# A change to a kernel

A Trainium2 kernel in raw Bass. Each change is traced through the code before it is run; then its result is given, and at the end why.

## The inputs

The reference program's inputs, by name, type and shape:

~~~text
x: float32 [8, 512, 256]
cond_1024: float32 [8, 256]
L0_cond_router_w: float32 [8, 256]
L0_cond_router_t_w: float32 [8, 256]
L0_cond_router_bias: float32 [8]
L0_cond_sw1: float32 [512, 256]
L0_cond_sw3: float32 [512, 256]
L0_cond_sw2: float32 [256, 512]
L0_cond_rw1: float32 [8, 128, 256]
L0_cond_rw2: float32 [8, 256, 128]
L1_cond_W1: float32 [256, 256]
L1_cond_b1: float32 [256]
L1_cond_W2: float32 [256, 256]
L1_cond_b2: float32 [256]
L2_cond_base_up: float32 [256, 256]
L2_cond_base_down: float32 [256, 256]
L2_cond_ln_gamma: float32 [256]
L2_cond_ln_beta: float32 [256]
L2_cond_W1: float32 [256, 256]
L2_cond_bias1: float32 [256]
L2_cond_W2: float32 [256, 8192]
L2_cond_bias2: float32 [8192]
L3_cond_Wxz: float32 [256, 256]
L3_cond_bxz: float32 [256]
L3_cond_Whz: float32 [256, 256]
L3_cond_bhz: float32 [256]
L3_cond_Wxr: float32 [256, 256]
L3_cond_bxr: float32 [256]
L3_cond_Whr: float32 [256, 256]
L3_cond_bhr: float32 [256]
L3_cond_Wxh: float32 [256, 256]
L3_cond_bxh: float32 [256]
L3_cond_Whh: float32 [256, 256]
L3_cond_bhh: float32 [256]
L3_cond_Whq: float32 [256, 256]
L3_cond_bhq: float32 [256]
~~~

## The kernel

This version passes the check below. Parts that the changes do not touch are left out, as marked.

~~~python
from contextlib import ExitStack
import numpy as np
import concourse.bass as bass
from concourse import mybir
ALU = mybir.AluOpType
ACT = mybir.ActivationFunctionType
F32 = mybir.dt.float32
BF16 = mybir.dt.bfloat16
F16 = mybir.dt.float16
U32 = mybir.dt.uint32
AX_X = mybir.AxisListType.X
AX_XY = mybir.AxisListType.XY
P = 128
B, T, D = 8, 512, 256
KC = D // P
TOK = P
STEPS = TOK // B
BLOCKS = T // STEPS
HS = 512
EXPERTS, HR = 8, 128
RANK = 8
BR = B * RANK
ADAPT = 4 * RANK * D
HPARTS = 2
W_TOP, S_TOP = 14, 12
X_TOP, F_TOP = 14, 14
PARTS = ((0, 0), (0, 1), (1, 0))
SW1, SW3, RW1 = 0, HS, 2 * HS
X_RUN = 4 * KC * len(PARTS)
Y_RUN = KC * KC * len(PARTS)
TURN = 7
WARM = 7
WARM_CN, WARM_SHARED, WARM_GATED = 1, 4, 4
GATE_OPS = 13
QUADS = P // 32
EARLY = 12 * B
Z, R, H = range(3)
PAIRS = ((2, 1), (3, 0))
SPAN = 32
EPS_GATE, EPS_LN = 1e-9, 1e-5
LEAST_PEAK = 2.0 ** -40
EXPONENT_BITS = 0x7F800000
def count(m, per, extra=0):
    return m[0] * (2 * per) + ((m[1] + 1) * per + extra)
def pair_count(m, per):
    return m[0] * per + (m[1] // 2 + 1) * per
def step_count(m, s):
    return m[0] * (2 * STEPS) + (m[1] * STEPS + s + 1)
def fitted(m, per=1):
    return (m[1] - 1) * per
def token_start(m):
    return m[0] * (2 * TOK) + m[1] * TOK
def build(nc, a, out, gates_dram):
    with ExitStack() as ctx:
        def sb(name, shape, dt=F32):
            return ctx.enter_context(nc.sbuf_tensor(name, shape, dt))
        def ps(name, shape=(P, 512), dt=F32):
            return ctx.enter_context(nc.psum_tensor(name, list(shape), dt))
        def sem(name):
            return ctx.enter_context(nc.semaphore(name))
# ... lines 61 to 80 left out
        whp = sb("whp", [P, HPARTS, 3, KC, D], F16)
# ... lines 82 to 104 left out
        xt = sb("xt", [P, 2, KC, TOK])
# ... lines 106 to 127 left out
        gates = sb("gates", [P, QUADS, EXPERTS, 32])
        comb_rows = sb("comb_rows", [P, 32])
# ... lines 130 to 183 left out
        def flat(t):
            return t.rearrange("p k b a -> p (k b a)")
        def before(par, s):
            return (par, s - 1) if s else (1 - par, STEPS - 1)
# ... lines 188 to 190 left out
        z_ps = [t[:, :].rearrange("p (a k t) -> p a k t", a=HPARTS, k=KC) for t in gate_z]
# ... lines 192 to 206 left out
        x_in = [sem("x_in0"), sem("x_in1")]
# ... lines 208 to 217 left out
        rows_ready = sem("rows_ready")
        w_scaled = sem("w_scaled")
        bits_set = sem("bits_set")
        comb_out = sem("comb_out")
        l0w3_in, l0o_in, own_in = (sem(n) for n in ("l0w3_in", "l0o_in", "own_in"))
        gates_in = sem("gates_in")
# ... lines 224 to 226 left out
        upw_hi, upw_done, xsum_done, xsum16_done, xtot_done, xpow_done, xfit_done, undo_done, xhi_done, xlo_done = (
            sem(n) for n in ("upw_hi", "upw_done", "xsum_done", "xsum16_done", "xtot_done", "xpow_done", "xfit_done",
                             "undo_done", "xhi_done", "xlo_done"))
# ... lines 230 to 249 left out
        def blocks(body):
            for b in range(BLOCKS):
                body((0, b), b % 2, b > 0, b < BLOCKS - 1, b < BLOCKS - 2, b < BLOCKS - 3)
        def filling(m, s):
            b, at = divmod(m[1] * STEPS + s - TURN, STEPS)
            return (0, b), b % 2, at, b > 0, 0 <= b < BLOCKS - 1, b < BLOCKS - 2, b < BLOCKS - 3
        def later(m, d):
            return (m[0], m[1] + d)
        @block.sync
        def _(sp):
            def load_x(m, par):
                at = token_start(m)
                sp.dma_start(xt[:, par], a["xT"][:, :, at:at + TOK]).then_inc(x_in[par], 16)
            def load_aw2(i):
                columns = slice(i * RANK * D, (i + 1) * RANK * D)
                sp.dma_start(aw2[:, :, columns], a["aw2"][:, :, columns]).then_inc(ad2_in[i], 16)
# ... lines 266 to 283 left out
            sp.dma_start(up[:], a["up"]).then_inc(up_in, 16)
            sp.dma_start(wx[:, R], a["wx"][R]).then_inc(wxr_in, 16)
            sp.dma_start(wx[:, Z], a["wx"][Z]).then_inc(wxz_in, 16)
            sp.dma_start(wx[:, H], a["wx"][H]).then_inc(wxh_in, 16)
            sp.dma_start(wq[:], a["wq"]).then_inc(wq_in, 16)
            def store(m):
                at = token_start(m)
                sp.wait_ge(out_done, count(m, 1))
                sp.dma_start(out[:, :, at:at + TOK], osb[:]).then_inc(stored, 16)
            def spread_gates(r):
                sp.wait_ge(rows_ready, r)
                sp.wait_ge(gates_in, 16 * (r - 1))
                sp.dma_start(gates_dram, comb_rows[:]).then_inc(comb_out, 16)
                sp.wait_ge(comb_out, 16 * r)
                sp.wait_ge(ge47_done, r)
                sp.wait_ge(ge03_done, r)
                sp.dma_start(gates[:], gates_dram.rearrange("(q e) j -> q e j", q=QUADS)[:, 0:EXPERTS]
                             .partition_broadcast(P)).then_inc(gates_in, 16)
            def body(m, par, has_y, has_l23, has_l0, has_router):
                if m[1] == 0:
                    spread_gates(2)
                if has_router:
                    sp.wait_ge(x1_done, count(later(m, 1), KC))
                    load_x(later(m, 3), 1 - par)
                if has_y:
                    store(later(m, -1))
                if has_router:
                    spread_gates(m[1] + 3)
            blocks(body)
            at = token_start((0, BLOCKS - 1))
# ... lines 314 to 319 left out
        def _(pool):
# ... lines 321 to 325 left out
            def exp_scores(m):
                pool.wait_ge(score_in, count(m, 1))
                pool.tensor_tensor(expn[:], euler[:], score[:], ALU.pow).then_inc(score_exp, 1)
            def fit_sum(m):
                pool.wait_ge(xsum_done, fitted(m))
                pool.tensor_scalar(xsum16[:], xsum[:], LEAST_PEAK, None, ALU.max).then_inc(xsum16_done, 1)
            def fit_back(m, par):
                pool.wait_ge(xpow_done, fitted(m))
                pool.tensor_scalar(undo[:, par, 1:2], xpow[:], fback[:], None, ALU.mult).then_inc(undo_done, 1)
                pool.wait_ge(undo_done, fitted(m, 3) - 2)
                pool.tensor_scalar(undo[:, par, 0:1], undo[:, par, 1:2], 0.5, None, ALU.mult).then_inc(undo_done, 1)
                pool.tensor_tensor(undo[:, par, 2:3], undo[:, par, 1:2], undo[:, par, 1:2], ALU.mult).then_inc(undo_done, 1)
# ... lines 338 to 344 left out
            pool.wait_ge(w_scaled, 6)
            pool.tensor_tensor(whp[:, 1], wrest[:], whp[:, 0], ALU.subtract).then_inc(split_w, 1)
            fit_sum((0, 2))
            pool.wait_ge(scales_done, 2)
            fit_back((0, 2), 0)
            pool.wait_ge(qsum_done, 1)
            pool.tensor_scalar(qsum16[:], qsum[:], LEAST_PEAK, None, ALU.max).then_inc(qsum16_done, 1)
            def body(m, par, has_y, has_l23, has_l0, has_router):
                if has_router:
                    fit_sum(later(m, 3))
                    exp_scores(later(m, 3))
                    fit_back(later(m, 3), 1 - par)
            blocks(body)
        @block.tensor
        def _(pe):
            def mm(o, w, x, start, stop):
                return pe.matmul(o, w, x, start=start, stop=stop, skip_group_check=True)
            def mm_loaded(o, w, x, start, stop):
                return pe.add_instruction(mybir.InstMatmult(
                    start_tensor_calc=start, stop_tensor_calc=stop, tile_size=(P, P), tile_position=(0, 0),
                    bass_skip_group_check=True, ldweights=False, name=nc.get_next_instruction_name(),
                    engine=mybir.EngineType.PE, ins=[pe.lower_ap(x), pe.lower_ap(w, for_matmul_weights=True)],
                    outs=[pe.lower_ap(o)]))
            def scores(m, par, slot=0):
                pe.wait_ge(x_in[par], pair_count(m, 16))
                for k in range(KC):
                    i = mm(score_ps[slot], xt[:, par, k], rw[:, k], k == 0, k == KC - 1)
                return i
            def up_chunks(ps_, w, par, chunks, done, last):
                for c in chunks:
                    for k in range(KC):
                        i = mm(ps_[:, c % 4 * TOK:(c % 4 + 1) * TOK], w[:, k, c * P:(c + 1) * P], xt[:, par, k],
                               k == 0, k == KC - 1)
                if last:
                    i.then_inc(done, 1)
            def x_products(m2, par, lo, hi):
                for n in range(lo, hi):
                    run, at = divmod(n, X_RUN)
                    c, at = divmod(at, KC * len(PARTS))
                    k, part = divmod(at, len(PARTS))
                    wpart, xpart = PARTS[part]
                    p_, base, done = ((A1, SW1, a1_done), (A3, SW3, a3_done), (E47, RW1 + HS, ex47_done),
                                      (A1, RW1, ex03_done))[run]
                    if n == 0:
                        if m2[1] == 2:
                            pe.wait_ge(upw_done, 4)
                        pe.wait_ge(xlo_done, fitted(m2))
                    if n == 3 * X_RUN:
                        pe.wait_ge(sa_done, count(m2, 1))
                    i = mm(p_[:, c * TOK:(c + 1) * TOK], upw[:, wpart, k, base + c * P:base + (c + 1) * P],
                           x16[:, par, xpart, k], at == 0, at == KC * len(PARTS) - 1)
                    if n % X_RUN == X_RUN - 1:
                        i.then_inc(done, 1)
                return i
            def sum_x(m, slot=0):
                pe.wait_ge(xsum16_done, fitted(m))
                mm(xsum_ps[slot], ones16[:], xsum16[:], True, True).then_inc(xtot_done, 1)
            def sum_q():
                pe.wait_ge(qsum16_done, 1)
                mm(qsum_ps, ones16[:], qsum16[:], True, True).then_inc(qtot_done, 1)
            def l0_out(half, kind, chunks, start=False, done=None):
                for n, c in enumerate(chunks):
                    w = sw2 if kind == "s" else rw2
                    g = gs[:, c * TOK:(c + 1) * TOK] if kind == "s" else ge[:, c // 4, c % 4 * TOK:(c % 4 + 1) * TOK]
                    i = mm(l0_ps[:, half], w[:, c, half * P:(half + 1) * P], g, start and n == 0, False)
                if done is not None:
                    i.then_inc(done, 1)
            def mid_base(m, halves_=range(KC)):
                for half in halves_:
                    for k in range(KC):
                        if half == 0:
                            pe.wait_ge(x2_done, count(m, KC, k + 1 - KC))
                        mm(mid_ps[:, half], down[:, k, half * P:(half + 1) * P], x2[:, k],
                           half == 0 and k == 0, False)
            def low_in_rank(x, start=False):
                for k in range(KC):
                    i = mm(low_ps, a2b1[:, k], x[:, k], start and k == 0, k == KC - 1)
                return i
            def mid_low(m):
                pe.wait_ge(um_done, count(m, 1))
                for half in range(KC):
                    i = mm(mid_ps[:, half], low[:, 1, half * P:(half + 1) * P], um[:], False, True)
                i.then_inc(mid_done, 1)
            def up_base(m, halves_=range(KC), start=False):
                for half in halves_:
                    for k in range(KC):
                        i = mm(mid_ps[:, half], up[:, k, half * P:(half + 1) * P], g2[:, k],
                           start and half == 0 and k == 0, False)
                return i
            def up_low(m):
                pe.wait_ge(vm_done, count(m, 1))
                for half in range(KC):
                    i = mm(mid_ps[:, half], low[:, 1, half * P:(half + 1) * P], vm[:], False, True)
                i.then_inc(l2_done, 1)
            def project_part(par, lo, hi):
                for n in range(lo, hi):
                    at, k = divmod(n, KC)
                    g, half = (R, Z, H)[at // KC], at % KC
                    o = z_ps[par][:, 0, half] if g == Z else rh_ps[par][:, g - 1, half]
                    i = mm(o, wx[:, g, k, half * P:(half + 1) * P], x3[:, par, k], False, False)
                return i
            def y_products(m, par, lo, hi):
                if m[1] == 0 and lo == 0:
                    pe.wait_ge(wq_low, KC)
                for n in range(lo, hi):
                    half, at = divmod(n, KC * len(PARTS))
                    k, part = divmod(at, len(PARTS))
                    wpart, spart = PARTS[part]
                    i = mm(y_ps[:, half].rearrange("p (s b) -> p s b", b=B), wqp[:, wpart, k, half * P:(half + 1) * P],
                           state[:, par, :, k, :, 1 - spart], at == 0, at == KC * len(PARTS) - 1)
                if hi == Y_RUN:
                    i.then_inc(y_done, 1)
            def last_y(lo, hi):
                at = slice(lo * B, hi * B)
                for n, (wpart, spart) in enumerate(((0, 0), (1, 0), (0, 1))):
                    if spart == 1:
                        pe.wait_ge(st_low, STEPS * (BLOCKS - 1) + hi + 1)
                    for half in range(KC):
                        for k in range(KC):
                            i = mm(y_ps[:, half, at].rearrange("p (s b) -> p s b", b=B),
                                   wqp[:, wpart, k, half * P:(half + 1) * P], state[:, 1, lo:hi, k, :, 1 - spart],
                                   n == 0 and half == 0 and k == 0, n == 2 and k == KC - 1)
                i.then_inc(y_done, 1)
            def load_first(g, wpart):
                pe.ldweights(whp[:, wpart, g, 0, 0:P])
            def recur(p_, g, wpart, view, part, last=None, loaded=False):
                for half in range(KC):
                    for k in range(KC):
                        put = mm_loaded if loaded and half == 0 and k == 0 else mm
                        i = put(p_[:, half], whp[:, wpart, g, k, half * P:(half + 1) * P], view[:, k, part], False,
                               last is not None)
                if last is not None:
                    i.then_inc(last, 1)
            def update_gate(par, now, old):
                for wpart in range(HPARTS):
                    for half in range(KC):
                        for k in range(KC):
                            i = mm(z_ps[par][:, :, half, now].rearrange("p a c -> p c a"), whp[:, wpart, Z, k, half * P:(half + 1) * P],
                                   old[:, k], False, wpart == HPARTS - 1)
                return i
            def first_reset_gate():
                pr = rh_ps[0][:, 0, :, 0:B]
                parts = state[:, 1, STEPS - 1].rearrange("p k b a -> p k a b")
                pe.wait_ge(st_hi, 1)
                pe.wait_ge(st_low, 1)
                pe.wait_ge(split_w, 1)
                pe.wait_ge(seeded, 1)
                recur(pr, R, 0, parts, 1)
                recur(pr, R, 1, parts, 1)
                recur(pr, R, 0, parts, 0)
            def first_step():
                experts_03_chunk((0, 1), 1, 0)
                pe.wait_ge(x3_done, 1)
                pe.wait_ge(wx_scaled, 1)
                project_part(0, 0, 4).then_inc(r_done, 1)
                pe.wait_ge(wx_scaled, 2)
                pe.wait_ge(seeded, 2)
                project_part(0, 4, 8)
                update_gate(0, slice(0, B), state[:, 1, STEPS - 1]).then_inc(z_done, 1)
                pe.wait_ge(wx_scaled, 3)
                pe.wait_ge(rg_done, 1)
                project_part(0, 8, 12)
            def step(m, par, s):
# ... lines 508 to 511 left out
                now = slice(s * B, (s + 1) * B)
                pr = rh_ps[par][:, 0, :, now]
                bp, bs = before(par, s)
                old = state[:, bp, bs]
                parts = old.rearrange("p k b a -> p k a b")
                load_first(R, 0)
                pe.wait_ge(st_hi, n)
                recur(pr, R, 0, parts, 1, loaded=True)
                recur(pr, R, 1, parts, 1)
                load_first(R, 0)
                pe.wait_ge(st_low, n)
                recur(pr, R, 0, parts, 0, r_done, loaded=True)
                update_gate(par, now, old).then_inc(z_done, 1)
            def step_end(m, par, s):
                n = step_count(m, s)
                ph = rh_ps[par][:, 1, :, s * B:(s + 1) * B]
                load_first(H, 0)
                pe.wait_ge(rh_hi, n)
                recur(ph, H, 0, rhp, 0, loaded=True)
                recur(ph, H, 1, rhp, 0)
                load_first(H, 0)
                pe.wait_ge(rh_low, n)
                recur(ph, H, 0, rhp, 1, h_done, loaded=True)
            def set_bits(t):
                return mm(t[:, :], zeros[:, 0:P], zeros[:], True, True)
            def keep_busy(times):
                for n in range(times):
                    mm(A1[:, :], zeros[:, 0:P], zeros[:], True, True)
            def experts_03_chunk(m, par, c):
                if c == 0:
                    pe.wait_ge(sa_done, count(m, 1))
                    pe.wait_ge(xpow_done, 1)
                up_chunks(A1, rw1, par, range(c, c + 1), ex03_done, c == 3)
            def between_z_h(m, par, s, has_y, has_l23, has_l0, has_router):
                m1, m2 = later(m, 1), later(m, 2)
                q = 1 - par
                if has_y and s == 0:
                    y_products(later(m, -1), q, 0, 9)
                if has_l0:
                    if m[1] < 0 and s == 10:
                        experts_03_chunk(m2, par, 2)
                    if m[1] >= 0:
                        for at, lo, hi in ((1, 11, 20), (9, 52, 61), (10, 75, 84)):
                            if s == at:
                                x_products(m2, par, lo, hi)
                    if s == 11:
                        if has_router:
                            pe.wait_ge(xpow_done, fitted(later(m, 3)))
                        pe.wait_ge(gs_done, count(m2, 1))
                        l0_out(0, "s", (0, 1), start=True)
                    if s == 12:
                        l0_out(1, "s", (1, 2))
                    if s == 13:
                        l0_out(0, "r", (6, 7))
                    if s == 14:
                        l0_out(1, "r", (6, 7))
                        pe.wait_ge(ge03_done, count(m2, 1))
                    if s == 15:
                        l0_out(0, "r", (3,))
                        l0_out(1, "r", (0,))
                if has_l23:
                    if s == 2:
                        mid_base(m1, (1,))
                    if s == 3:
                        mid_low(m1)
                    if s == 4:
                        pe.wait_ge(g2_done, count(m1, 1))
                        low_in_rank(g2, start=True)
                    if s == 5:
                        pe.wait_ge(vm_done, count(m1, 1))
                        up_base(m1, (1,))
                    if s == 7:
                        project_part(q, 3, 5)
                    if s == 8:
                        project_part(q, 8, 10)
                if has_router and s == 6:
                    scores(later(m, 3), 1 - par).then_inc(scores_done, 1)
                if m[1] == BLOCKS - 2 and (s in (1, 6) or s > 8) or m[1] == BLOCKS - 1 and s > 0:
                    keep_busy(2)
            def between_steps(m, par, s, has_y, has_l23, has_l0, has_router):
                m1, m2 = later(m, 1), later(m, 2)
                q = 1 - par
                if has_y and s == 0:
                    y_products(later(m, -1), q, 9, Y_RUN)
                if has_l0:
                    if m[1] < 0 and s in (9, 10):
                        experts_03_chunk(m2, par, 2 * (s - 9) + 1)
                    if m[1] >= 0:
                        for at, lo, hi in ((0, 0, 11), (1, 20, 24), (2, 24, 28), (3, 28, 42), (4, 42, 46), (5, 46, 48),
                                           (8, 48, 52), (9, 61, 75), (10, 84, 96)):
                            if s == at:
                                x_products(m2, par, lo, hi)
                    if s == 11:
                        l0_out(0, "s", (2, 3))
                        l0_out(1, "s", (0,))
                    if s == 12:
                        l0_out(1, "s", (3,))
                        pe.wait_ge(ge47_done, count(m2, 1))
                        l0_out(0, "r", (4, 5))
                    if s == 13:
                        l0_out(1, "r", (4, 5))
                    if s == 14:
                        l0_out(0, "r", (0, 1, 2))
                    if s == 15:
                        l0_out(1, "r", (1, 2, 3), done=l0_done)
                        if m[1] < 0:
                            sum_q()
                if has_l23:
                    if s == 1:
                        mid_base(m1, (0,))
                    if s == 2:
                        low_in_rank(x2).then_inc(u_done, 1)
                    if s == 4:
                        up_base(m1, (0,)).then_inc(v_done, 1)
                    if s == 5:
                        up_low(m1)
                    if s == 6:
                        pe.wait_ge(x3_done, count(m1, 1))
                        pe.wait_ge(seeded, 2 * (m1[1] + 1))
                        project_part(q, 0, 3)
                    if s == 7:
                        if has_router:
                            sum_x(later(m, 3))
                        project_part(q, 5, 8)
                    if s == 8:
                        project_part(q, 10, 12)
                if m[1] == BLOCKS - 2 and (s > 8 or s in (3,)) or m[1] == BLOCKS - 1 and s > 0 and s != 5:
                    keep_busy(3)
                if m[1] == BLOCKS - 1 and s == 5:
                    pe.wait_ge(ysb_done, BLOCKS - 1)
                    last_y(0, EARLY // B)
                if m[1] == BLOCKS - 2 and s in (0, 5, 8):
                    keep_busy(1)
            def body(m, par, has_y, has_l23, has_l0, has_router):
                for s in range(STEPS):
                    step(m, par, s)
                    between_z_h(*filling(m, s))
                    step_end(m, par, s)
                    between_steps(*filling(m, s))
            def shared_up(m, par):
                pe.wait_ge(l0w_in, 16)
                up_chunks(A1, sw1, par, range(4), a1_done, True)
            def gated_up(m, par):
                pe.wait_ge(l0w3_in, 16)
                up_chunks(A3, sw3, par, range(4), a3_done, True)
            def experts_47(m, par):
                pe.wait_ge(l0r_in, 16)
                up_chunks(E47, rw1, par, range(4, 8), ex47_done, True)
            def experts_03(m, par):
                pe.wait_ge(sa_done, count(m, 1))
                up_chunks(A1, rw1, par, range(0, 4), ex03_done, True)
            def spread(m):
                pe.wait_ge(gating, count(m, GATE_OPS))
                for group in (1, 0):
                    for e in range(4):
                        i = mm(spread_ps[group][:, e * TOK:(e + 1) * TOK],
                               comb[:, 4 * group + e:4 * group + e + 1].to_broadcast([P, P]), ident[:], True, True)
                    i.then_inc(spread_done, 1)
            def out_shared(m):
                pe.wait_ge(gs_done, count(m, 1))
                pe.wait_ge(l0o_in, 32)
                l0_out(0, "s", (0, 1, 2, 3), start=True)
                l0_out(1, "s", (0, 1, 2, 3))
            def out_47(m):
                pe.wait_ge(ge47_done, count(m, 1))
                l0_out(0, "r", (4, 5, 6, 7))
                l0_out(1, "r", (4, 5, 6, 7))
            def out_03(m):
                pe.wait_ge(ge03_done, count(m, 1))
                l0_out(0, "r", (0, 1, 2, 3))
                l0_out(1, "r", (0, 1, 2, 3), done=l0_done)
            def adapt(p, part):
                slot = PAIRS[p][part]
                pe.wait_ge(ad2_in[slot], 16)
                for r in range(2):
                    shift = SPAN - B - (2 * part + r) * B
                    for k in range(KC):
                        for t in range(QUADS):
                            at = (slot * RANK + 2 * t + r) * D
                            i = mm(pair_ps[p][t * SPAN:(t + 1) * SPAN], ah[:, k, shift:shift + SPAN],
                                   aw2[:, k, at:at + D], part == 0 and r == 0 and k == 0, part == 1 and r == 1 and k == KC - 1)
                i.then_inc(adapt_pe, 1)
            m0, m1 = (0, 0), (0, 1)
            def warm(times):
                for n in range(times):
                    mm(gate_rh[0][:, :], zeros[:, 0:P], zeros[:], True, True)
# ... lines 698 to 703 left out
            i.then_inc(setup_pe, 1)
            scores(m0, 0).then_inc(scores_done, 1)
            warm(WARM_CN)
            pe.wait_ge(ident_in, 16)
# ... lines 708 to 715 left out
            gated_up(m0, 0)
            scores(m1, 1, 1).then_inc(scores_done, 1)
            pe.wait_ge(l1_in, 16)
            for half in range(KC):
# ... lines 720 to 743 left out
            for k in range(KC):
                i = mm(score_ps[0], xahead[:, k], rw[:, k], k == 0, k == KC - 1)
            i.then_inc(scores_done, 1)
            out_03(m0)
            set_bits(gate_rh[1])
# ... lines 749 to 769 left out
            low_in_rank(x2).then_inc(u_done, 1)
            set_bits(gate_rh[0]).then_inc(bits_set, 1)
            up_chunks(E47, rw1, 1, range(5, 6), ex47_done, False)
            pe.wait_ge(sa_done, 2)
            sum_x((0, 2), 1)
            adapt(1, 0)
            up_chunks(E47, rw1, 1, range(6, 8), ex47_done, True)
            pe.wait_ge(low_dve, 2)
            mid_low(m0)
            pe.wait_ge(g2_done, 1)
            pe.wait_ge(gs_done, 2)
            for k in range(KC):
                i = mm(A3[:, 0:TOK], a2b1[:, k], g2[:, k], k == 0, k == KC - 1)
            i.then_inc(v_done, 1)
            adapt(1, 1)
            pe.wait_ge(up_in, 16)
            up_base(m0, start=True)
            pe.wait_ge(vm_done, 1)
            pe.wait_ge(low_dve, 3)
            up_low(m0)
            set_bits(gate_z[0]).then_inc(bits_set, 1)
            first_reset_gate()
            pe.wait_ge(x_in[0], 32)
            blocks(body)
            pe.wait_ge(ysb_done, BLOCKS)
            pe.wait_ge(st_hi, STEPS * BLOCKS + 1)
            last_y(EARLY // B, STEPS)
        @block.scalar
        def _(act):
            def func(o, i, f, **kw):
                return act.activation(o, i, f, **kw)
            def tanh_a1(m, scale=0.5):
                act.wait_ge(a1_done, count(m, 1))
                func(sig1[:], A1[:, :], ACT.Tanh, scale=scale).then_inc(a1_sig, 1)
            def gelu_experts(m, group, p_, ready, done, scale=1.0):
                act.wait_ge(ready, count(m, 1))
                func(pe_e[:, group], p_[:, :], ACT.Gelu, scale=scale).then_inc(done, 1)
            def sum_sizes(m, x):
                func(spent[:], x, ACT.Abs, accum_out=xsum[:]).then_inc(xsum_done, 1)
            def split_x(m, par):
                act.wait_ge(xfit_done, fitted(m))
                func(x16[:, par, 0], xt[:, par], ACT.Copy, scale=xfit[:]).then_inc(xhi_done, 1)
            def out_rows(m, hi=TOK):
                act.wait_ge(y_done, count(m, 1))
                for half in range(KC):
                    i = func(ysb[:, half, 0:hi], y_ps[:, half, 0:hi], ACT.Identity, scale=yscale[:],
                             bias=bq[:, half:half + 1])
                i.then_inc(ysb_done, 1)
            def last_x3():
                act.wait_ge(x3_done, BLOCKS)
                for half in range(KC):
                    i = func(x3b[:, half], x3[:, 1, half, EARLY:TOK], ACT.Identity, bias=bq[:, half:half + 1])
                i.then_inc(x3b_done, 1)
            def gelu_mid(m):
                act.wait_ge(mid_done, count(m, 1))
                func(g2[:], mid_ps, ACT.Gelu).then_inc(g2_done, 1)
            def after(m, par, s, has_y, has_l23, has_l0, has_router):
                m1, m2 = later(m, 1), later(m, 2)
                q = 1 - par
# ... lines 829 to 849 left out
                if has_l0 and m[1] >= 0:
                    if s == 2:
                        act.wait_ge(undo_done, fitted(m2, 3))
                        tanh_a1(m2, undo[:, 1 - q, 0:1])
                    if s == 10:
# ... lines 855 to 859 left out
                if has_router and s == 5:
                    act.wait_ge(x_in[q], pair_count(later(m, 3), 16))
                    sum_sizes(later(m, 3), xt[:, q])
                if has_router and s == 9:
                    split_x(later(m, 3), q)
            def split_q(k):
                if k == 0:
                    act.wait_ge(qfit_done, 2)
                func(wqp[:, 0, k], wq[:, k], ACT.Copy, scale=qfit[:]).then_inc(wq_hi, 1)
            def seed_rh(par):
                func(gate_rh[par][:, :].rearrange("p (a t) -> p a t", a=4), seed[:, 0:2].rearrange("p g k -> p (g k)").unsqueeze(2).to_broadcast([P, 4, TOK]),
                     ACT.Copy).then_inc(seeded, 1)
            def seed_z(par):
                func(gate_z[par][:, :].rearrange("p (a t) -> p a t", a=4), seed[:, 2:4].rearrange("p g k -> p (g k)").unsqueeze(2).to_broadcast([P, 4, TOK]),
                     ACT.Copy).then_inc(seeded, 1)
            tanh_scale = [act.alloc_register(f"tanh_scale{g}") for g in range(3)]
            def body(m, par, has_y, has_l23, has_l0, has_router):
                for s in range(STEPS):
                    n = step_count(m, s)
                    now = slice(s * B, (s + 1) * B)
                    act.wait_ge(r_done, n)
                    func(rg[:], rh_ps[par][:, 0, :, now], ACT.Tanh, scale=tanh_scale[R]).then_inc(rg_done, 1)
                    bp, bs = before(par, s)
                    act.wait_ge(st_all, n)
                    func(halves[:, bp, :, bs * B:(bs + 1) * B], hist[:, bp, bs, :, :, 1], ACT.Copy, scale=0.5).then_inc(half_done, 1)
                    act.wait_ge(zsum_done, n)
                    func(zg[:], zsum[:], ACT.Tanh, scale=tanh_scale[Z]).then_inc(zg_done, 1)
                    act.wait_ge(h_done, n)
                    func(hin[:, :, :, 0], rh_ps[par][:, 1, :, now], ACT.Tanh, scale=tanh_scale[H]).then_inc(ht_done, 1)
                    after(*filling(m, s))
            act.dma_start(rtw[:], a["rtw"]).then_inc(l0_in, 16)
            act.dma_start(rw[:], a["rw"]).then_inc(l0_in, 16)
            act.dma_start(rbias[:], a["rbias"].partition_broadcast(P)).then_inc(const_in, 16)
            act.dma_start(iota[:], a["iota"]).then_inc(const_in, 16)
            act.dma_start(xt[:, 1], a["xT"][:, :, TOK:2 * TOK]).then_inc(x_in[1], 16)
            act.dma_start(lnab[:], a["lnab"]).then_inc(lnab_in, 16)
            act.dma_start(bx[:], a["bx"]).then_inc(bias_in, 16)
            act.dma_start(bh[:], a["bh"]).then_inc(bias_in, 16)
            act.dma_start(bq[:], a["bq"]).then_inc(bq_in, 16)
            act.dma_start(own[:], a["own"]).then_inc(own_in, 16)
            act.dma_start(xahead[:], a["xT"][:, :, 2 * TOK:3 * TOK]).then_inc(ahead_in, 16)
            act.dma_start(abias[:], a["abias"]).then_inc(abias_in, 16)
            m0, m1 = (0, 0), (0, 1)
# ... lines 903 to 906 left out
            gelu_experts(m0, 0, A1, ex03_done, pe03_done)
            act.wait_ge(rows_ready, 1)
            act.dma_start(gates_dram, comb_rows[:]).then_inc(comb_out, 16)
            act.wait_ge(setup_dve, 8)
            func(l1sig[:], l1pre[:], ACT.Tanh, scale=0.5).then_inc(setup_act, 1)
            act.wait_ge(lnab_in, 16)
            act.wait_ge(setup_pe, 5)
            act.wait_ge(zeroed, 1)
            for half in range(KC):
                i = func(ah[:, half, SPAN - B:SPAN], gate_z[0][:, half * B:(half + 1) * B], ACT.Gelu,
                         bias=lnab[:, 2, half:half + 1])
            i.then_inc(setup_act, 1)
            act.wait_ge(x1_done, KC)
            act.dma_start(xt[:, 0], a["xT"][:, :, 2 * TOK:3 * TOK]).then_inc(x_in[0], 16)
            tanh_a1(m1)
            act.wait_ge(scales_done, 1)
            for g in range(3):
                func(wrest[:, g], wh[:, g], ACT.Copy, scale=wscale[:, g:g + 1]).then_inc(w_scaled, 1)
            act.wait_ge(comb_out, 16)
            act.dma_start(gates[:], gates_dram.rearrange("(q e) j -> q e j", q=QUADS)[:, 0:EXPERTS]
                          .partition_broadcast(P)).then_inc(gates_in, 16)
            for g in range(3):
                func(whp[:, 0, g], wh[:, g], ACT.Copy, scale=wscale[:, g:g + 1]).then_inc(w_scaled, 1)
            act.wait_ge(scales_done, 2)
            func(upw[:, 0, :, SW1:SW1 + HS], sw1[:], ACT.Copy, scale=fscale[:]).then_inc(upw_hi, 1)
            func(upw[:, 0, :, SW3:SW3 + HS], sw3[:], ACT.Copy, scale=fscale[:]).then_inc(upw_hi, 1)
            act.wait_ge(ahead_in, 16)
            sum_sizes((0, 2), xahead[:])
            for k in range(KC):
                func(upw[:, 0, k, RW1:], rw1[:, k], ACT.Copy, scale=fscale[:]).then_inc(upw_hi, 1)
# ... lines 937 to 954 left out
        def _(dve):
            def add_router_bias(m, slot=0):
                dve.wait_ge(scores_done, count(m, 1))
                dve.scalar_tensor_tensor(score[:], score_ps[slot], -1.0, tbias[:], ALU.mult, ALU.subtract)\
                   .then_inc(score_in, 1)
# ... lines 960 to 997 left out
            def comb_to_rows(m):
                dve.wait_ge(gating, count(m, GATE_OPS))
                if m[1] > 1:
                    dve.wait_ge(comb_out, 16 * (m[1] - 1))
                dve.transpose(comb_rows[:], comb[:]).then_inc(rows_ready, 1)
            def fit_q():
                dve.wait_ge(qtot_done, 1)
                dve.tensor_scalar(qpow[:].bitcast(U32), qsum_ps.bitcast(U32), EXPONENT_BITS, None,
                                  ALU.bitwise_and).then_inc(qfit_done, 1)
                dve.wait_ge(qfit_done, 1)
                dve.tensor_scalar(yscale[:], qpow[:], qscale[:], 0.5, ALU.mult, ALU.mult)
                dve.reciprocal(qfit[:], qpow[:]).then_inc(qfit_done, 1)
            def rest_q(k):
                dve.wait_ge(wq_hi, k + 1)
                dve.scalar_tensor_tensor(wqp[:, 1, k], wq[:, k], qfit[:], wqp[:, 0, k], ALU.mult, ALU.subtract)\
                   .then_inc(wq_low, 1)
            def silu_a1_part(m, part):
                columns = slice(part * 2 * TOK, (part + 1) * 2 * TOK)
                if part == 0:
                    dve.wait_ge(a1_sig, count(m, 1))
                i = dve.scalar_tensor_tensor(sa[:, columns], sig1[:, columns], 1.0, A1[:, columns], ALU.add, ALU.mult)
                if part == 1:
                    i.then_inc(sa_done, 1)
            def silu_a1(m):
                dve.wait_ge(a1_sig, count(m, 1))
                dve.scalar_tensor_tensor(sa[:], sig1[:], 1.0, A1[:, :], ALU.add, ALU.mult).then_inc(sa_done, 1)
            def times_a3(m):
                dve.wait_ge(a3_done, count(m, 1))
                dve.wait_ge(sa_done, count(m, 1))
                dve.tensor_tensor(gs[:], sa[:], A3[:, :], ALU.mult).then_inc(gs_done, 1)
            def times_a3_part(m, par, part):
                columns = slice(part * 2 * TOK, (part + 1) * 2 * TOK)
                if part == 0:
                    dve.wait_ge(a3_done, count(m, 1))
                    dve.wait_ge(sa_done, count(m, 1))
                    dve.wait_ge(undo_done, fitted(m, 3))
                i = dve.scalar_tensor_tensor(gs[:, columns], sa[:, columns], undo[:, par, 2:3], A3[:, columns],
                                             ALU.mult, ALU.mult)
                if part == 1:
                    i.then_inc(gs_done, 1)
            def times_spread(m, group, mine, done):
                dve.wait_ge(mine, count(m, 1))
                dve.wait_ge(spread_done, 2 * m[1] + 2 - group)
                dve.tensor_tensor(ge[:, group], pe_e[:, group], spread_ps[group][:, :], ALU.mult).then_inc(done, 1)
            def times_gate_part(m, group, part, mine, done):
                columns = slice(part * 2 * TOK, (part + 1) * 2 * TOK)
                at = 4 * group + 2 * part
                if part == 0:
                    dve.wait_ge(mine, count(m, 1))
                    dve.wait_ge(gates_in, 16 * m[1])
                i = dve.tensor_tensor(ge[:, group, columns].rearrange("p (e q j) -> p e q j", e=2, q=QUADS),
                                      pe_e[:, group, columns].rearrange("p (e q j) -> p e q j", e=2, q=QUADS),
                                      gates[:, :, at:at + 2].rearrange("p q e j -> p e q j"), ALU.mult)
                if part == 1:
                    i.then_inc(done, 1)
            def fit_x(m, slot=0):
                dve.wait_ge(xtot_done, fitted(m))
                dve.tensor_scalar(xpow[:].bitcast(U32), xsum_ps[slot].bitcast(U32), EXPONENT_BITS, None,
                                  ALU.bitwise_and).then_inc(xpow_done, 1)
            def fit_x_end(m):
                dve.wait_ge(xpow_done, fitted(m))
                dve.reciprocal(xfit[:], xpow[:]).then_inc(xfit_done, 1)
            def rest_x(m, par, k):
                dve.wait_ge(xhi_done, fitted(m))
                i = dve.scalar_tensor_tensor(x16[:, par, 1, k], xt[:, par, k], xfit[:], x16[:, par, 0, k],
                                             ALU.mult, ALU.subtract)
                if k == KC - 1:
                    i.then_inc(xlo_done, 1)
            def rest_up(n, at, w):
                dve.wait_ge(upw_hi, n)
                dve.scalar_tensor_tensor(upw[:, 1, :, at:at + HS], w, fscale[:], upw[:, 0, :, at:at + HS],
                                         ALU.mult, ALU.subtract).then_inc(upw_done, 1)
            def finish_l0(m, par):
                dve.wait_ge(l0_done, count(m, 1))
                for k in range(KC):
                    dve.scalar_tensor_tensor(x1[:, k], l0_ps[:, k], 1.0 / 6.0, xt[:, par, k], ALU.mult, ALU.add)\
                       .then_inc(x1_done, 1)
            def l1(m, k):
                dve.wait_ge(x1_done, count(m, KC, k + 1 - KC))
                g = gate2[:, k].unsqueeze(1).to_broadcast([P, STEPS, B])
                dve.tensor_tensor(x2[:, k].rearrange("p (t b) -> p t b", b=B),
                                  x1[:, k].rearrange("p (t b) -> p t b", b=B), g, ALU.mult).then_inc(x2_done, 1)
            def keep_own(m, dst, part, ready, done):
                dve.wait_ge(ready, count(m, 1))
                dve.tensor_tensor(dst[:], own[:, part], low_ps, ALU.mult).then_inc(done, 1)
            def finish_l2(m, par):
                dve.wait_ge(l2_done, count(m, 1))
                dve.scalar_tensor_tensor(x3[:, par], x2[:], 2.0, mid_ps, ALU.mult, ALU.add).then_inc(x3_done, 1)
            def y_add(m, par, hi=TOK):
                dve.wait_ge(ysb_done, count(m, 1))
                if m[1] > 0:
                    dve.wait_ge(stored, count(m, 16, -16))
                dve.tensor_tensor(osb[:, :, 0:hi], ysb[:, :, 0:hi], x3[:, par, :, 0:hi], ALU.add).then_inc(out_done, 1)
            def early(m, par, s, has_y, has_l23, has_l0, has_router):
                m1, m2, m3 = later(m, 1), later(m, 2), later(m, 3)
                q = 1 - par
# ... lines 1094 to 1120 left out
                if has_router:
# ... lines 1122 to 1131 left out
                    if s == 10:
                        rest_x(m3, q, 0)
            def late(m, par, s, has_y, has_l23, has_l0, has_router):
                m1, m3 = later(m, 1), later(m, 3)
                if has_l23:
# ... lines 1137 to 1144 left out
                if m[1] == 0 and s == 0:
                    fit_q()
            def body(m, par, has_y, has_l23, has_l0, has_router):
                for s in range(STEPS):
                    n = step_count(m, s)
                    bp, bs = before(par, s)
                    old = hist[:, bp, bs, :, :, 1]
                    new = hist[:, par, s]
                    early(*filling(m, s))
                    dve.wait_ge(rg_done, n)
                    dve.scalar_tensor_tensor(rhp[:, :, 0], rg[:], 1.0, old, ALU.add, ALU.mult).then_inc(rh_hi, 1)
                    dve.scalar_tensor_tensor(rh[:], rg[:], 1.0, old, ALU.add, ALU.mult).then_inc(rh_all, 1)
                    z_now = z_ps[par][:, :, :, s * B:(s + 1) * B]
                    dve.wait_ge(z_done, n)
                    dve.tensor_reduce(zsum[:], z_now.rearrange("p a k c -> p k c a"), AX_X, ALU.add).then_inc(zsum_done, 1)
                    dve.wait_ge(rh_all, n)
                    dve.tensor_tensor(rhp[:, :, 1], rh[:], rhp[:, :, 0], ALU.subtract).then_inc(rh_low, 1)
                    late(*filling(m, s))
                    dve.wait_ge(zg_done, n)
                    dve.scalar_tensor_tensor(zin[:, :, :, 1], zg[:], -1.0, nsscale[:], ALU.add, ALU.mult)
                    dve.wait_ge(half_done, n)
                    dve.scalar_tensor_tensor(hin[:, :, :, 1], zg[:], 1.0, halves[:, bp, :, bs * B:(bs + 1) * B], ALU.add, ALU.mult).then_inc(zh_done, 1)
                    dve.wait_ge(ht_done, n)
                    dve.wait_ge(zh_done, n)
                    dve.tensor_tensor_scan(flat(state[:, par, s]), flat(zin[:]), flat(hin[:]), 0.0, ALU.mult, ALU.add)\
                       .then_inc(st_hi, 1)
                    dve.tensor_tensor_scan(flat(new), flat(zin[:]), flat(hin[:]), 0.0, ALU.mult, ALU.add).then_inc(st_all, 1)
                    dve.wait_ge(st_all, n + 1)
                    dve.tensor_tensor(state[:, par, s, :, :, 0], new[:, :, :, 1], state[:, par, s, :, :, 1], ALU.subtract)\
                       .then_inc(st_low, 1)
            c_ = [0]
            def link(i):
                c_[0] += 1
                i.then_inc(setup_dve, 1)
                dve.wait_ge(setup_dve, c_[0])
# ... lines 1180 to 1197 left out
            def gates_whole(m):
                for k in range(GATE_OPS):
                    gate_op(m, k)
# ... lines 1201 to 1291 left out
            def add_low_bias(p, ready):
                dve.wait_ge(adapt_pe, ready)
                dve.tensor_tensor(low[:, p], pair_ps[p], abias[:, p], ALU.add).then_inc(low_dve, 1)
# ... lines 1295 to 1317 left out
def kernel(**inputs):
# ... lines 1319 to 1321 left out
    def rows(w):
        return np.ascontiguousarray(w.reshape(-1, P, w.shape[-1]).transpose(1, 0, 2))
    def vec(v):
        return v.reshape(KC, P).T
# ... lines 1326 to 1330 left out
    arrays = {
# ... lines 1332 to 1352 left out
        "iota": np.tile(np.arange(EXPERTS, dtype=np.float32), (P, 1)),
# ... lines 1354 to 1358 left out
    for name, v in arrays.items():
        v = np.ascontiguousarray(v)
        feeds[f"in_{name}"] = v
        handles[name] = nc.dram_tensor(f"in_{name}", v.shape, mybir.dt.from_np(v.dtype), kind="ExternalInput").ap()
    out = nc.dram_tensor("out_0", (P, KC, T * B), F32, kind="ExternalOutput").ap()
    gates_dram = nc.dram_tensor("gates_t", (P, 32), F32).ap()
# ... lines 1365 to 1369 left out
~~~

## The check

Each version is built for the chip and then run in the instruction-level simulator with its race detector on. The run must end, and the outputs must be finite and agree with the reference within bounds. A version can fail by a data race, a semaphore race, a deadlock, NaN or inf, wrong values, a read of memory that it has not written, or a refusal by the build. The simulator fills memory that was never written with NaN and refuses most reads of bytes that still belong to an earlier tile.

## Change 1, to the kernel above

~~~diff
--- before.py
+++ after.py
@@ -290,17 +290,22 @@
                 at = token_start(m)
                 sp.wait_ge(out_done, count(m, 1))
                 sp.dma_start(out[:, :, at:at + TOK], osb[:]).then_inc(stored, 16)
+            sp.wait_ge(x1_done, KC)
+            load_x((0, 2), 0)
             def spread_gates(r):
-                sp.wait_ge(rows_ready, r)
-                sp.wait_ge(gates_in, 16 * (r - 1))
-                sp.dma_start(gates_dram, comb_rows[:]).then_inc(comb_out, 16)
+                if r > 1:
+                    sp.wait_ge(rows_ready, r)
+                    sp.wait_ge(gates_in, 16 * (r - 1))
+                    sp.dma_start(gates_dram, comb_rows[:]).then_inc(comb_out, 16)
                 sp.wait_ge(comb_out, 16 * r)
-                sp.wait_ge(ge47_done, r)
-                sp.wait_ge(ge03_done, r)
+                if r > 1:
+                    sp.wait_ge(ge47_done, r)
+                    sp.wait_ge(ge03_done, r)
                 sp.dma_start(gates[:], gates_dram.rearrange("(q e) j -> q e j", q=QUADS)[:, 0:EXPERTS]
                              .partition_broadcast(P)).then_inc(gates_in, 16)
             def body(m, par, has_y, has_l23, has_l0, has_router):
                 if m[1] == 0:
+                    spread_gates(1)
                     spread_gates(2)
                 if has_router:
                     sp.wait_ge(x1_done, count(later(m, 1), KC))
@@ -475,9 +480,12 @@
                                last is not None)
                 if last is not None:
                     i.then_inc(last, 1)
-            def update_gate(par, now, old):
+            def update_gate_first(par, now, old):
+                for k in range(KC):
+                    mm(z_ps[par][:, 0, 0, now], whp[:, 1, Z, k, 0:P], old[:, k, :, 1], False, False)
+            def update_gate(par, now, old, low_halves=range(KC)):
                 for wpart in range(HPARTS):
-                    for half in range(KC):
+                    for half in range(KC) if wpart == 0 else low_halves:
                         for k in range(KC):
                             i = mm(z_ps[par][:, :, half, now].rearrange("p a c -> p c a"), whp[:, wpart, Z, k, half * P:(half + 1) * P],
                                    old[:, k], False, wpart == HPARTS - 1)
@@ -493,7 +501,6 @@
                 recur(pr, R, 1, parts, 1)
                 recur(pr, R, 0, parts, 0)
             def first_step():
-                experts_03_chunk((0, 1), 1, 0)
                 pe.wait_ge(x3_done, 1)
                 pe.wait_ge(wx_scaled, 1)
                 project_part(0, 0, 4).then_inc(r_done, 1)
@@ -518,10 +525,11 @@
                 pe.wait_ge(st_hi, n)
                 recur(pr, R, 0, parts, 1, loaded=True)
                 recur(pr, R, 1, parts, 1)
+                update_gate_first(par, now, old)
                 load_first(R, 0)
                 pe.wait_ge(st_low, n)
                 recur(pr, R, 0, parts, 0, r_done, loaded=True)
-                update_gate(par, now, old).then_inc(z_done, 1)
+                update_gate(par, now, old, (1,)).then_inc(z_done, 1)
             def step_end(m, par, s):
                 n = step_count(m, s)
                 ph = rh_ps[par][:, 1, :, s * B:(s + 1) * B]
@@ -551,7 +559,7 @@
                     if m[1] < 0 and s == 10:
                         experts_03_chunk(m2, par, 2)
                     if m[1] >= 0:
-                        for at, lo, hi in ((1, 11, 20), (9, 52, 61), (10, 75, 84)):
+                        for at, lo, hi in ((1, 10, 20), (9, 50, 60), (10, 73, 83)):
                             if s == at:
                                 x_products(m2, par, lo, hi)
                     if s == 11:
@@ -581,11 +589,11 @@
                         pe.wait_ge(vm_done, count(m1, 1))
                         up_base(m1, (1,))
                     if s == 7:
-                        project_part(q, 3, 5)
+                        project_part(q, 2, 4)
                     if s == 8:
-                        project_part(q, 8, 10)
+                        project_part(q, 7, 9)
                 if has_router and s == 6:
-                    scores(later(m, 3), 1 - par).then_inc(scores_done, 1)
+                    scores(later(m, 3), 1 - par)
                 if m[1] == BLOCKS - 2 and (s in (1, 6) or s > 8) or m[1] == BLOCKS - 1 and s > 0:
                     keep_busy(2)
             def between_steps(m, par, s, has_y, has_l23, has_l0, has_router):
@@ -597,10 +605,14 @@
                     if m[1] < 0 and s in (9, 10):
                         experts_03_chunk(m2, par, 2 * (s - 9) + 1)
                     if m[1] >= 0:
-                        for at, lo, hi in ((0, 0, 11), (1, 20, 24), (2, 24, 28), (3, 28, 42), (4, 42, 46), (5, 46, 48),
-                                           (8, 48, 52), (9, 61, 75), (10, 84, 96)):
+                        for at, lo, hi in ((0, 0, 10), (1, 20, 24), (2, 24, 28), (3, 28, 41), (4, 41, 45), (5, 45, 48),
+                                           (9, 60, 73), (10, 83, 96)):
                             if s == at:
                                 x_products(m2, par, lo, hi)
+                    if s == 6:
+                        i = x_products(m2, par, 48, 50)
+                        if has_router:
+                            i.then_inc(scores_done, 1)
                     if s == 11:
                         l0_out(0, "s", (2, 3))
                         l0_out(1, "s", (0,))
@@ -628,13 +640,13 @@
                     if s == 6:
                         pe.wait_ge(x3_done, count(m1, 1))
                         pe.wait_ge(seeded, 2 * (m1[1] + 1))
-                        project_part(q, 0, 3)
-                    if s == 7:
+                        project_part(q, 0, 2)
                         if has_router:
                             sum_x(later(m, 3))
-                        project_part(q, 5, 8)
+                    if s == 7:
+                        project_part(q, 4, 7)
                     if s == 8:
-                        project_part(q, 10, 12)
+                        project_part(q, 9, 12)
                 if m[1] == BLOCKS - 2 and (s > 8 or s in (3,)) or m[1] == BLOCKS - 1 and s > 0 and s != 5:
                     keep_busy(3)
                 if m[1] == BLOCKS - 1 and s == 5:
@@ -776,6 +788,7 @@
             up_chunks(E47, rw1, 1, range(6, 8), ex47_done, True)
             pe.wait_ge(low_dve, 2)
             mid_low(m0)
+            experts_03_chunk(m1, 1, 0)
             pe.wait_ge(g2_done, 1)
             pe.wait_ge(gs_done, 2)
             for k in range(KC):
@@ -789,7 +802,6 @@
             up_low(m0)
             set_bits(gate_z[0]).then_inc(bits_set, 1)
             first_reset_gate()
-            pe.wait_ge(x_in[0], 32)
             blocks(body)
             pe.wait_ge(ysb_done, BLOCKS)
             pe.wait_ge(st_hi, STEPS * BLOCKS + 1)
@@ -807,6 +819,7 @@
             def sum_sizes(m, x):
                 func(spent[:], x, ACT.Abs, accum_out=xsum[:]).then_inc(xsum_done, 1)
             def split_x(m, par):
+                act.wait_ge(x_in[par], pair_count(m, 16))
                 act.wait_ge(xfit_done, fitted(m))
                 func(x16[:, par, 0], xt[:, par], ACT.Copy, scale=xfit[:]).then_inc(xhi_done, 1)
             def out_rows(m, hi=TOK):
@@ -916,15 +929,10 @@
                 i = func(ah[:, half, SPAN - B:SPAN], gate_z[0][:, half * B:(half + 1) * B], ACT.Gelu,
                          bias=lnab[:, 2, half:half + 1])
             i.then_inc(setup_act, 1)
-            act.wait_ge(x1_done, KC)
-            act.dma_start(xt[:, 0], a["xT"][:, :, 2 * TOK:3 * TOK]).then_inc(x_in[0], 16)
             tanh_a1(m1)
             act.wait_ge(scales_done, 1)
             for g in range(3):
                 func(wrest[:, g], wh[:, g], ACT.Copy, scale=wscale[:, g:g + 1]).then_inc(w_scaled, 1)
-            act.wait_ge(comb_out, 16)
-            act.dma_start(gates[:], gates_dram.rearrange("(q e) j -> q e j", q=QUADS)[:, 0:EXPERTS]
-                          .partition_broadcast(P)).then_inc(gates_in, 16)
             for g in range(3):
                 func(whp[:, 0, g], wh[:, g], ACT.Copy, scale=wscale[:, g:g + 1]).then_inc(w_scaled, 1)
             act.wait_ge(scales_done, 2)
~~~

### Trace

1. Inventory, in diff order.
 - SP: gains a wait on `x1_done` and `load_x((0, 2), 0)` (`xt[:, 0]`, `x_in[0]`). `spread_gates(1)` is added; for r = 1 it only waits on `comb_out` and fills `gates` (`gates_in`).
 - PE: `update_gate_first` is new, and `update_gate` gains `low_halves` (`z_ps`, `whp`, `state`).
 - `first_step` loses expert chunk 0; it now follows `mid_low(m0)` in the setup (bank A1).
 - `x_products` and `project_part` ranges are redistributed.
 - `scores_done` moves from `scores` to `x_products(m2, par, 48, 50)` at filling step 6 (E47). `sum_x` moves from step 7 to step 6.
 - PE loses the wait `x_in[0] >= 32`; `split_x` gains a wait on `x_in`.
 - ACT: loses the block-2 load, its waits on `x1_done` and `comb_out`, and the first fill of `gates`.

2. Block-2 load of `xt[:, 0]`. SP waits `x1_done >= 2`. `finish_l0` for block 0 raises it once per k after `l0_done`, so the DVE reads, and the PE reads behind them, are over. Who reads block 2 there?
 - `split_x((0, 2), 0)` now waits `pair_count((0,2),16)` = (2//2+1)*16 = 32.
 - `rest_x` waits `xhi_done`, so it is behind `split_x`.
 - `finish_l0` of block 2 follows `l0_done`, which follows products that wait `xlo_done`.
 - Block 2's scores and sizes use `xahead`. PE's printed uses in blocks -1 and 0 are `xt[:, 1]` for expert chunks (block 1) and scores (block 3).
 
 The removed PE wait guarded no printed read. The next increment of `x_in[0]` (block 4) waits `x1_done >= 6`, behind the ACT wait for 32, so the semaphore has no race.

3. `gates`. Row DMA 1 stays on ACT and gives `comb_out` 16. SP waits 16, then fills `gates`, giving `gates_in` 16. Can r = 1 skip `ge47_done`? Block 0 multiplies through `times_spread` from PSUM; the first printed reader is `times_gate_part` of block 1, which waits 16*1. No earlier reader exists. For r = 2, SP waits `gates_in >= 16` before overwriting `gates_dram`, and `ge47_done`/`ge03_done >= 2` before overwriting `gates`. `comb_to_rows` of block 2 waits `comb_out >= 16` before replacing the rows, and SP's second increment follows `rows_ready` 2. Closed.

4. Can SP block the fill? Its new wait needs block 0's x1, and block 0 uses no `gates`. ACT also waited for the same x1 before that fill. The printed SP loads are issued earlier. No cycle appears.

5. ACT lost its x1 wait. `tanh_a1(m1)` overwrites `sig1`: ACT's earlier `gelu_experts(m0, 0, ...)` waited `ex03_done`, which PE raised after `sa_done >= 1`, so the old `sig1` was consumed. Could a gelu of block 1 overwrite `pe_e[:, 1]` early? `ex47_done` 2 comes from `up_chunks(E47, ..., range(6, 8), ...)`, behind `low_in_rank(x2)`, whose x2 derives from x1 and therefore from the old gate products. The wait for that x2 is in left-out PE lines. The order survives on the printed chain.

6. Product coverage. Between z and h precedes between steps, so the order is 0-10, 10-20, 20-24, 24-28, 28-41, 41-45, 45-48, 48-50, 50-60, 60-73, 73-83, 83-96. No gap or repeat. Increments fall at n = 23, 47, 71, 95, in steps 1, 5, 9, 10 as before. n = 72, which waits `sa_done`, stays in step 9. The added increment is on n = 49, which carries no other.
 Projections: 0-2, 2-4, 4-7, 7-9, 9-12, complete, behind the `x3_done` and `seeded` waits at step 6.

7. New update gate. `update_gate_first` adds `whp[:, 1, Z, k, 0:P]` times `old[:, k, :, 1]`, the high state, into `[:, 0, 0, now]`. Then `update_gate` does weight part 0 for both halves and part 1 for half 1 only. For half 0 the term low weight times high state is present; only low times low is lost. `tensor_reduce` sums both `a` planes, so the plane chosen does not matter. The reset and candidate gates in `recur` already use exactly these three products. Output and moving operand are both 8 columns, operands are F16: legal. `first_step` keeps the full default form.
 Half 0 no longer gets a stop flag. The Trainium skill's PSUM page says `last_mm` has no observable effect, and `l0_out` passes False on every product.

8. Does the early write collide with DVE's read of the z bank? The last reduction of `z_ps[par]` raises `zsum_done`; ACT's `zg` follows, then DVE's scan raises `st_hi`. PE writes after `st_hi >= n`, so that read is over. The high elements are written by the scan; the later DVE subtraction writes only index 0, which the new product does not read. `load_first(R, 0)` comes after the new matmuls, so `mm_loaded` finds R's weights.

9. `sum_x` at step 6 waits `xsum16_done`. ACT's `sum_sizes` is at filling step 5 and Pool's `fit_sum` follows it; neither needs PE's step 6. Bank use: PE's wait on `xpow_done` before `l0_out` starts at step 11 suggests `xsum_ps[0]` is beside `l0_ps`. `sum_x` now follows `pe.wait_ge(x3_done, ...)`, so `finish_l2` has finished with `mid_ps`. If that bank is shared, the access is ordered.

10. `scores_done`. The signal is raised after n = 49, so a score read cannot overlap those two products if scores share E47. The next E47 write is n = 50 at step 9, later than before. Counts stay: three in the setup, then one per block 0 to 28, where `has_l0` also holds. Could `sum_x`, issued after the signal, meet the score read in one bank? Scores are written at step 6 before the `x3_done` wait, which suggests they are not in the mid bank. The PSUM aliases and the step of `add_router_bias` in `early` are left out; this stays unproved.

11. Chunk 0 in the setup. It waits `sa_done >= 2`, already passed before `sum_x((0, 2), 1)`, and `xpow_done >= 1`. That is raised by `fit_x` after `xtot_done`, already issued. Could DVE place `fit_x` after something needing `v_done` or `l2_done`? That would deadlock, but DVE's setup is left out. Chunk 0 also falls between `adapt(1, 0)` and `adapt(1, 1)`; its start clears A1's bits, harmful only if `pair_ps[1]` is in A1. The `xpow_done` wait before A1 suggests `xsum_ps[1]` is in A1, and `adapt(1, 0)` runs with no such wait, which argues against that alias. Chunks 1 to 3 follow in order and raise `ex03_done` once. The printed setup has no other A1 write in between.

12. Weighing. No printed line shows a fault. The riskiest new access is the early z-bank write, closed by `pe.wait_ge(st_hi, n)`. The largest unseen risks are a deadlock over `xpow_done` in the setup and a bank conflict around the scores. The forecast is a pass.

Verdict before the run: it passes the check (chance of passing: 77 in 100).

### Result

The version passed the check. It also gave the right result on a Trainium2 chip.

## Why change 1 passed

A near version failed with a data race:

~~~text
RaceCondition: Single-core race (core 0)
READ(xt) without proper synchronization with prior op WRITE(xt) that updates x_in0 to 32, but this READ only waited on x_in0 >= 16. The prior op is SDMA packets on HWDGE queue of SP (qSPDynamicHW) engines 0,1,2,3,4,5,6,7,8,9,10,11,12,13,14,15 (#24 on engine 0).
Prior Instruction I-77 :  SP DMACopy wait:S[x1_done]>=2 out=[dt.float32@xt_set:[[512, 128], [128, 2], [1, 128]]] in=[dt.float32@in_xT_set+256:[[4096, 256], [1, 1], [1, 128]]] queue=qSPDynamicHW mode=Copy oob_is_err=True cce_op=AluOpType.bypass single_packet=False ant_dge_precooked=False  update:S[x_in0]+=16
[cut]
~~~

From that version to this one:

~~~diff
--- before.py
+++ after.py
@@ -594,5 +594,5 @@
                         project_part(q, 7, 9)
                 if has_router and s == 6:
-                    scores(later(m, 3), 1 - par).then_inc(scores_done, 1)
+                    scores(later(m, 3), 1 - par)
                 if m[1] == BLOCKS - 2 and (s in (1, 6) or s > 8) or m[1] == BLOCKS - 1 and s > 0:
                     keep_busy(2)
@@ -607,7 +607,11 @@
                     if m[1] >= 0:
                         for at, lo, hi in ((0, 0, 10), (1, 20, 24), (2, 24, 28), (3, 28, 41), (4, 41, 45), (5, 45, 48),
-                                           (6, 48, 50), (9, 60, 73), (10, 83, 96)):
+                                           (9, 60, 73), (10, 83, 96)):
                             if s == at:
                                 x_products(m2, par, lo, hi)
+                    if s == 6:
+                        i = x_products(m2, par, 48, 50)
+                        if has_router:
+                            i.then_inc(scores_done, 1)
                     if s == 11:
                         l0_out(0, "s", (2, 3))
@@ -816,4 +820,5 @@
                 func(spent[:], x, ACT.Abs, accum_out=xsum[:]).then_inc(xsum_done, 1)
             def split_x(m, par):
+                act.wait_ge(x_in[par], pair_count(m, 16))
                 act.wait_ge(xfit_done, fitted(m))
                 func(x16[:, par, 0], xt[:, par], ACT.Copy, scale=xfit[:]).then_inc(xhi_done, 1)
~~~

The easiest place to break was the block-2 load of `xt[:, 0]`. At real step 0, `filling` gives block -1, step 9, so `after` calls `split_x((0, 2), 0)`. Its scale comes from sizes of `xahead`, so `xfit_done` says nothing about the DMA into `xt`.

In the passing kernel `pe.wait_ge(x_in[0], 32)` stood before `blocks(body)`. ACT reaches `after` only past `act.wait_ge(h_done, n)`, which PE raises behind that wait. The change removes the PE wait and moves the load to SP.

`act.wait_ge(x_in[par], pair_count(m, 16))` replaces it: (2 // 2 + 1) * 16 = 32. `rest_x` is covered through `xhi_done`. The next load into slot 0, block 4, waits `x1_done` >= 6, behind those reads.

The near version lacked the ACT wait. Its message names SP's DMA, waiting `x1_done` >= 2 and raising `x_in0` to 32, and a READ of `xt` covered only to 16. The reader is cut off; it is likely `split_x`. Only the third hunk adds a wait on `x_in`. The deciding rule is in the message: the read must be ordered behind the increment to 32. The Trainium skill's DMA page agrees that data has landed only once the full increment has arrived. The version also gave the right result on a chip.

The trace in hindsight. The forecast was right. Step 2 decided it: the new wait comes to 32 and the later readers stand behind `split_x`. One sentence there is false: "The removed PE wait guarded no printed read." In the passing kernel it guarded `split_x((0, 2), 0)` at real step 0, through `h_done`.

Steps 3, 4, 5, 7, 9, 10 and 11 leaned partly on left-out lines, for setup calls, dtypes or PSUM aliases. The pass settles the doubts of steps 10 and 11 for this version in the simulator: no conflict around the scores, no deadlock over `xpow_done`. The correct chip result does not by itself prove the order of each access.

To carry over. When a wait is removed from one engine and a DMA moves to another queue, list the reads on other engines that the wait covered through later semaphores. Check that each now waits for the full count, especially where its scale was computed from a different copy of the data.
